# Gated windowed cross-attention with residual, then routed expert mixing, over eight batches

A Trainium2 kernel in raw Bass, and a series of changes to it. Each change is traced through the code, then its result is given.

The kernel walks 64 units of 256 columns (eight batches of eight) through a software pipeline whose queue order comes from the slot numbers in SLOTS: a unit stage recurs every 16 slots, a batch stage every 128. The tensor engine does projections, scores, transposes and mixing; the scalar engine does exp, Gelu and the high halves; the vector and GpSimd engines do reductions, residuals and the low halves. Seven PSUM banks form a ring: `take` hands each product, except those kept in `PR` such as the router logits, the bank that is scheduled free earliest, together with the semaphore count of that bank's last reader. Writers wait for that count, and all other hand-overs between engines are explicit semaphore waits. Norm statistics live in `ln1` (two copies) and `ln2`.

## The inputs

The reference program's inputs, by name, type and shape:

~~~text
x: float32 [8, 512, 2048]
ctx_4096: float32 [8, 512, 2048]
mask_Bx1x4096_ff1: float32 [8, 1, 2048]
g_xattn: float32 [1]
g_ffn: float32 [1]
L0_xattn_Wq: float32 [256, 512]
L0_xattn_bq: float32 [256]
L0_xattn_Wk: float32 [256, 512]
L0_xattn_bk: float32 [256]
L0_xattn_Wv: float32 [256, 512]
L0_xattn_bv: float32 [256]
L0_xattn_Wo: float32 [512, 256]
L0_xattn_bo: float32 [512]
L0_ffn_router_weight: float32 [64, 2048]
L0_ffn_router_bias: float32 [64]
L0_ffn_expert_bias: float32 [64, 2048]
~~~

## The kernel

This version passes the check below. Parts that the changes do not touch are left out, as marked.

~~~python
from contextlib import ExitStack
import concourse.bass as bass
from concourse import mybir
F32 = mybir.dt.float32
F32R = mybir.dt.float32r
BF16 = mybir.dt.bfloat16
F16 = mybir.dt.float16
ALU = mybir.AluOpType
ACT = mybir.ActivationFunctionType
AX = mybir.AxisListType
NB, D, S = 8, 512, 2048
DT = D // 128
E = 256
H, DH = 8, 32
W = 128
U = 256
NU = S // U
SB = S // 128
NX = 64
EPS = 1e-5
BIG = 1e9
QSCALE = 1.0 / float(DH) ** 0.5
def bf16_parts(v):
    import numpy as np
    parts, rest = [], np.float32(v)
    for _ in range(3):
        bits = np.array([rest], np.float32).view(np.uint32)
        bits = (bits + 0x7FFF + ((bits >> 16) & 1)) & np.uint32(0xFFFF0000)
        p = bits.view(np.float32)[0]
        parts.append(float(p))
        rest = np.float32(rest - p)
    return parts
SLOTS = dict(
    rows=-11.75, z32=-25.75, z_hi=-17, z_lo=-17.5, q=-11, q_ev=-12, k=-9, k_ev=-6.5,
    c_hi=-13.25, c_lo=-10.5, v=-10, v_ev=-6.75, v_gap=-5,
    S=0, top=2.75, split=5.75, MT=7.5, mt_ev=9, ST=13.5, exp=16.25, DEN=18.25, PV=20.75, rc=19, on=21,
    gelu=24, mg=5, ot_hi=25.5, ot_lo=29.25, WO=30, WO_gap=1.5, xt=32, x1=35.25, bn2=39.5,
    h=35.75, hT=39.75, hT_gap=0.25, ht_hi=42.25, ht_lo=44.25, R=49.75,
    norm2=25.25, c_base=34.5, L=33.5, LT=35.25, c_top=35.75, c_exp=39.25, c_w=41.25, wT=43, wt_hi=43.5, wt_lo=42.5, mix=44.5, m_gap=0.25,
    sx=44.75, sx_gap=1.5, x2=46.5, rl=54.75, rl_gap=1,
    x_1=0.5, x_gap=3.75, bn1=66.75, bn1_gap=1.75, norm1=96.75,
)
G_IDENT, G_MXB = 2, 8
V_SUM, V_PICK, V_ROWS, V_SEL, V_ONES3, V_IDB, V_BQ = 3, 5, 9, 11, 12, 13, 14
V_KEEP, V_SW = 4, 6
def gated_block_kernel(nc, x, ctx, mask, g_x, g_f, wqT, wkT, wvT, woT, bq, bk, bv, bo, wrT, rb, eb, out):
    with ExitStack() as st:
        def sb(name, shape, dt=F32):
            return st.enter_context(nc.sbuf_tensor(name, shape, dt))
        def pb(name):
            return st.enter_context(nc.psum_tensor(name, [128, 512], F32))
        def sem(name):
            return st.enter_context(nc.semaphore("s_" + name))
        def f32(ap):
            return ap.bitcast(F32)
        TU = NB * NU
        TP = 2 * TU
        NC, NV, NRW, NR, NO = 2, 4, 3, 7, 3
        C = SLOTS
        X = [sb(f"X{i}", [128, DT, S]) for i in range(2)]
        wqk_hi = sb("wqk_hi", [128, DT, 2 * E], F32R)
        wqk_lo = sb("wqk_lo", [128, DT, 2 * E], F32R)
        wv_hi = sb("wv_hi", [128, DT, E], F32R)
        wv_lo = sb("wv_lo", [128, DT, E], F32R)
        wo_hi = sb("wo_hi", [128, 2, D], F32R)
        wo_lo = sb("wo_lo", [128, 2, D], F32R)
        wr2 = sb("wr2", [128, SB, 2 * NX], F32R)
        eb2 = sb("eb2", [128, S], F32R)
        z32 = sb("z32", [128, DT, U])
        z_hi = sb("z_hi", [128, DT, U], F32R)
        z_lo = sb("z_lo", [128, DT, U], F32R)
        cx = [sb(f"cx{i}", [128, DT, W]) for i in range(NC)]
        cx_hi = sb("cx_hi", [128, DT, W], F32R)
        cx_lo = sb("cx_lo", [128, DT, W], F32R)
        q32 = [sb(f"q32_{i}", [128, 2, U]) for i in range(2)]
        k32 = [sb(f"k32_{i}", [128, 2, U]) for i in range(2)]
        P = sb("P", [128, 4, 2, 2, W])
        v32 = [sb(f"v32_{i}", [128, E]) for i in range(NV)]
        mx = [sb(f"mx{i}", [128, 4, 4]) for i in range(2)]
        mr = sb("mr", [128, 4, 4])
        mxb = sb("mxb", [128, 4, 8, 4], BF16)
        mxT = [sb(f"mxT{i}", [128, W], BF16) for i in range(2)]
        sel = [sb(f"sel{i}", [128, 4, W], BF16) for i in range(NRW)]
        pick = sb("pick", [128, 5])
        ones32 = sb("ones32", [128, DH])
        o32 = [sb(f"o32_{i}", [128, 2, U]) for i in range(NO)]
        ot_hi = sb("ot_hi", [128, 2, U], F32R)
        ot_lo = sb("ot_lo", [128, 2, U], F32R)
        hc = [sb(f"hc{i}", [128, DT, U]) for i in range(2)]
        ht_hi = [sb(f"ht_hi{i}", [128, D], F32R) for i in range(2)]
        ht_lo = [sb(f"ht_lo{i}", [128, D], F32R) for i in range(2)]
        mg = [sb(f"mg{i}", [128, U]) for i in range(2)]
        ident = sb("ident", [128, 128])
        id2 = sb("id2", [128, NX])
        ones3 = sb("ones3", [128, 128], BF16)
        oneb = sb("oneb", [128, 128], BF16)
        xt = [sb(f"xt{i}", [128, 2, U]) for i in range(2)]
        cst = sb("cst", [128, 24])
        idb = sb("idb", [128, 128], BF16)
        rbb = sb("rbb", [128, NX])
        bnst = sb("bnst", [128, DT, 4, 6])
        mv = sb("mv", [128, DT, 2])
        bn2 = sb("bn2", [128, DT, 4, 6])
        mv2 = sb("mv2", [128, DT, 2])
        ln1 = [sb(f"ln1_{i}", [128, 3, DT]) for i in range(2)]
        ln2 = sb("ln2", [128, 3, DT])
        L = sb("L", [128, D])
# ... lines 108 to 114 left out
        sc = sb("sc", [128, DT, 8])
        wt_hi = sb("wt_hi", [128, DT, 128], F32R)
        wt_lo = sb("wt_lo", [128, DT, 128], F32R)
        onef = sb("onef", [128, 128])
        half = sb("half", [128, DT])
        gate = sb("gate", [128, DT])
        ring = [pb(f"ring{i}") for i in range(NR)]
        PR = pb("PR")
        BQ, BK, TG, TF, BV, BO = 0, 2, 4, 5, 6, 8
# ... lines 124 to 132 left out
        rows_d = nc.dram_tensor("rows_d", (3, 128, 128), BF16, kind="Internal").ap()
# ... lines 134 to 137 left out
        sm_small, sm_wq, sm_wk, sm_wv, sm_mT, sm_wo = (sem("w_" + n) for n in ("x", "q", "k", "v", "mT", "o"))
        sm_rb, sm_wr, sm_eb, sm_rowsd = (sem("w_" + n) for n in ("rb", "r", "eb", "rows"))
        g_set, v_set, v_w, v_m, a_w, a_tg, pe_set = (sem(n) for n in (
            "g_set", "v_set", "v_w", "v_m", "a_w", "a_tg", "pe_set"))
        x_half = [sem(f"xh{t}") for t in range(DT)]
        x_in = [[sem(f"x{i}_{t}") for t in range(DT)] for i in range(2)]
        cx_in = [sem(f"cx{i}") for i in range(NC)]
        rows_in = [sem(f"rows{i}") for i in range(NRW)]
        mg_in = [sem(f"mg{i}") for i in range(2)]
        out_done = [sem(f"out{t}") for t in range(DT)]
        bn1_v, agg1_v, neg1_v, rstd1_g = (sem(n) for n in ("bn1", "agg1", "neg1", "rstd1"))
        z32_g, zhi_a, zlo_g, qk_pe, q_a, k_v = (sem(n) for n in ("z32", "zhi", "zlo", "qk", "q", "k"))
        cxhi_a, cxlo_g, v_pe, v_a = (sem(n) for n in ("cxhi", "cxlo", "vpe", "v"))
        s_pe, mx_v, part_v, mt_pe, mt_a, st_pe, exp_a, den_pe, pv_pe, rc_v, on_v = (sem(n) for n in (
            "S", "mx", "part", "MT", "mxT", "ST", "exp", "DEN", "PV", "rc", "on"))
        gelu_a, othi_a, otlo_g, wo_pe, xt_v, x1_g = (sem(n) for n in ("gelu", "othi", "otlo", "WO", "xt", "x1"))
        bn2_v, agg2_v, neg2_v, rstd2_g, h_a, ht_pe, hthi_a, htlo_v, r_pe = (sem(n) for n in (
            "bn2", "agg2", "neg2", "rstd2", "h", "hT", "hthi", "htlo", "R"))
        l_a, lt_pe, dm_v, base_v, lg_v, t8_v, neg_v, mr_v, sel_v, ex_a, w2_v, ac_v = (sem(n) for n in (
            "L", "LT", "dm", "base", "lg", "t8", "neg", "mr", "sel", "ex", "w2", "ac"))
        wm_v, wT_pe, wthi_a, wtlo_v, mix_pe, sx_a, x2_v = (sem(n) for n in (
            "wm", "wT", "wthi", "wtlo", "mix", "sx", "x2"))
        TICKS = range(-32 * 8, 8 * (128 * (NB + 1) + 96))
        SPLIT = -48
        def due(t, lag, slots=16, count=TU):
            n, r = divmod(t - round(8 * lag), round(8 * slots))
            return (n,) if r == 0 and 0 <= n < count else ()
        def batch(t, lag):
            return due(t, 128 + lag, 128, NB)
        def x_loaded(b, t):
            return x_in[b % 2][t], 16 * (1 + 4 * (b // 2)) if b % 2 == 0 else 16 * 4 * (b // 2 + 1)
        def out_value(b):
            return 16 * 4 * (b + 1)
        block = st.enter_context(nc.Block())
        free = [(-10 ** 6, i, None, 0) for i in range(NR)]
        bank_of = {}
        def take(key, t, held, freed_by, n):
            at, i, last_reader, k = min(free)
            free.remove((at, i, last_reader, k))
            bank_of[key] = i, last_reader, k
            free.append((t + round(8 * held), i, freed_by, n))
        for t in TICKS:
            for u in due(t, C["S"]):
                for g in range(4):
                    take(("S", 4 * u + g), t, C["top"] - C["S"] + g / 8, mx_v, 4 * u + g + 1)
            for u in due(t, C["q"]):
                take(("q", u), t, C["q_ev"] - C["q"], q_a, u + 1)
            for u in due(t, C["k"]):
                take(("k", u), t, C["k_ev"] - C["k"], k_v, u + 1)
            for w in range(2):
                for u in due(t, (8 + C["v_gap"]) * w + C["v"]):
                    take(("v", 2 * u + w), t, C["v_ev"] - C["v"], v_a, 2 * u + w + 1)
            for u in due(t, C["MT"]):
                take(("MT", u), t, C["mt_ev"] - C["MT"], mt_a, u + 1)
            for u in due(t, C["ST"]):
                for g in range(4):
                    take(("ST", 4 * u + g), t, C["exp"] - C["ST"] + g / 2, exp_a, 4 * u + g + 1)
            for u in due(t, C["DEN"]):
                take(("DEN", u), t, C["rc"] - C["DEN"], rc_v, u + 1)
            for u in due(t, C["PV"]):
                take(("PV", u), t, C["on"] - C["PV"], on_v, u + 1)
            for j in range(2):
                for u in due(t, C["WO"] + C["WO_gap"] * j):
                    take(("WO", 2 * u + j), t, C["xt"] - C["WO"], xt_v, 2 * u + j + 1)
            for a in range(2):
                for u in due(t, C["hT"] + C["hT_gap"] * a):
                    take(("hT", 2 * u + a), t, C["ht_lo"] - C["hT"], htlo_v, 2 * u + a + 1)
            for b in batch(t, C["LT"]):
                take(("LT", b), t, C["c_top"] - C["LT"], lg_v, b + 1)
            for b in batch(t, C["wT"]):
                take(("wT", b), t, C["wt_lo"] - C["wT"], wtlo_v, b + 1)
            for i in range(16):
                for b in batch(t, C["mix"] + C["m_gap"] * i):
                    take(("mix", b * 16 + i), t, C["x2"] - C["mix"], x2_v, b * 16 + i + 1)
        def bank(kind, n):
            return ring[bank_of[kind, n][0]]
        @block.tensor
        def _(e):
            def keep_on(o, n):
                for _ in range(n):
                    e.matmul(o, wqk_hi[:, 0, 0:128], eb2[:, 0:512], True, True)
            def project(u, kind):
                _, freed, n = bank_of["qk"[kind], u]
                if freed:
                    e.wait_ge(freed, n)
                if u == 0:
                    e.wait_ge(v_w, kind + 1)
                if kind == 0:
                    e.wait_ge(zhi_a, u + 1)
                    e.wait_ge(zlo_g, u + 1)
                for m in range(2):
                    o = bank("qk"[kind], u)[:, m * U:(m + 1) * U]
                    cols = slice(kind * E + m * 128, kind * E + (m + 1) * 128)
                    for t in range(DT):
                        e.matmul(o, wqk_hi[:, t, cols], z_hi[:, t, :], t == 0, False)
                        e.matmul(o, wqk_lo[:, t, cols], z_hi[:, t, :], False, False)
                        last = e.matmul(o, wqk_hi[:, t, cols], z_lo[:, t, :], False, t == DT - 1)
                last.then_inc(qk_pe, 1)
            def v_mm(p):
                _, freed, n = bank_of["v", p]
                if freed:
                    e.wait_ge(freed, n)
                if p == 0:
                    e.wait_ge(v_w, 3)
                e.wait_ge(cxhi_a, p + 1)
                e.wait_ge(cxlo_g, p + 1)
                o = bank("v", p)[:, 0:E]
                for k in range(DT):
                    e.matmul(o, cx_hi[:, k, :], wv_hi[:, k, :], k == 0, False)
                    e.matmul(o, cx_hi[:, k, :], wv_lo[:, k, :], False, False)
                    last = e.matmul(o, cx_lo[:, k, :], wv_hi[:, k, :], False, k == DT - 1)
                last.then_inc(v_pe, 1)
            def scores(u):
                if u == 0:
                    e.wait_ge(v_set, V_ONES3)
                e.wait_ge(q_a, u + 1)
# ... lines 254 to 270 left out
            def turn_max(u):
                _, freed, n = bank_of["MT", u]
                if freed:
                    e.wait_ge(freed, n)
                if u == 0:
                    e.wait_ge(v_set, V_IDB)
                if u == TU - 1:
                    keep_on(bank("MT", u)[:], 14)
                e.wait_ge(part_v, 4 * (u + 1))
                e.transpose(bank("MT", u)[:, 0:W // 2].bitcast(BF16), mxb[:].rearrange("p g k w -> p (g k w)"),
                            idb[:]).then_inc(mt_pe, 1)
            def scores_turned(u):
                if u == TU - 1:
                    _, freed, n = bank_of["ST", 4 * u]
                    e.wait_ge(freed, n)
                    keep_on(bank("ST", 4 * u)[:], 5)
                e.wait_ge(mt_a, u + 1)
                for w in range(2):
                    for m in range(2):
                        for g in range(4):
                            if w == 0 and m == 0:
                                _, freed, n = bank_of["ST", 4 * u + g]
                                if freed:
                                    e.wait_ge(freed, n)
                            head = slice(32 * g, 32 * g + 32)
                            o = bank("ST", 4 * u + g)[:, (2 * m + w) * W:(2 * m + w + 1) * W]
                            e.matmul(o, sel[u % NRW][head, 2 * m + w, :], mxT[u % 2][head, :], w == 0 and m == 0, False)
                for w in range(2):
                    cols = slice(w * W, (w + 1) * W)
                    for m in range(2):
                        for g in range(4):
                            head = slice(32 * g, 32 * g + 32)
                            o = bank("ST", 4 * u + g)[:, (2 * m + w) * W:(2 * m + w + 1) * W]
                            last = e.matmul(o, k32[u % 2][head, m, cols], q32[u % 2][head, m, cols], False, w == 1 and m == 1)
                last.then_inc(st_pe, 1)
            def sums(u):
                _, freed, n = bank_of["DEN", u]
                if freed:
                    e.wait_ge(freed, n)
                e.wait_ge(exp_a, 4 * (u + 1))
                for g in range(4):
                    last = e.matmul(bank("DEN", u)[32 * g:32 * g + 32, :], ones32[:], P[:, g, :, :, :].rearrange("p m w i -> p (m w i)"), True, True)
                last.then_inc(den_pe, 1)
# ... lines 314 to 345 left out
            def r_turn(u, a):
                n = 2 * u + a
                _, freed, k = bank_of["hT", n]
                if freed:
                    e.wait_ge(freed, k)
                if a == 0:
                    if u >= TU - 2:
                        keep_on(bank("hT", n)[:], 8 if u == TU - 2 else 16)
                    e.wait_ge(h_a, u + 1)
                for t in range(DT):
                    last = e.transpose(bank("hT", n)[:, t * 128:(t + 1) * 128], hc[u % 2][:, t, a * 128:(a + 1) * 128], ident[:])
                last.then_inc(ht_pe, 1)
            def r_mm(u, a):
                n = 2 * u + a
                b, c = divmod(u, NU)
                if n == 0:
                    e.wait_ge(v_w, 6)
                    e.wait_ge(v_m, V_SW)
                if c == 0 and a == 0 and b:
                    e.wait_ge(l_a, b)
                e.wait_ge(htlo_v, n + 1)
                e.matmul(PR[:], wr2[:, 2 * c + a, :], ht_hi[a][:], c == 0 and a == 0, False)
                e.matmul(PR[:], wr2[:, 2 * c + a, :], ht_lo[a][:], False, c == NU - 1 and a == 1).then_inc(r_pe, 1)
            def c_turn(b):
                _, freed, k = bank_of["LT", b]
                if freed:
                    e.wait_ge(freed, k)
                if b == NB - 1:
                    keep_on(bank("LT", b)[:], 3)
                e.wait_ge(l_a, b + 1)
                for t in range(DT):
                    last = e.matmul(bank("LT", b)[:, t * NX:(t + 1) * NX], L[:, t * 128:(t + 1) * 128], id2[:], True, True)
                last.then_inc(lt_pe, 1)
            def w_turn(b):
                _, freed, k = bank_of["wT", b]
                if freed:
                    e.wait_ge(freed, k)
                if b == NB - 1:
                    keep_on(bank("wT", b)[:], 20)
                e.wait_ge(w2_v, b + 1)
                for t in range(DT):
                    last = e.transpose(bank("wT", b)[:, t * 128:(t + 1) * 128], w2[:, t, :, :].rearrange("p a x -> p (a x)"), ident[:])
                last.then_inc(wT_pe, 1)
            def mix(b, t, c):
                i = (b * DT + t) * 4 + c
                _, freed, k = bank_of["mix", i]
                if freed:
                    e.wait_ge(freed, k)
                if t == 0 and c == 0:
                    if b == 0:
                        e.wait_ge(v_w, 7)
                    if b == NB - 1:
                        keep_on(bank("mix", i)[:], 5)
                    e.wait_ge(wtlo_v, b + 1)
                cols = slice(c * 512, (c + 1) * 512)
                e.matmul(bank("mix", i)[:], wt_hi[:, t, :], eb2[:, cols], True, False)
                e.matmul(bank("mix", i)[:], wt_lo[:, t, :], eb2[:, cols], False, True).then_inc(mix_pe, 1)
            for t in TICKS:
                if t == SPLIT:
# ... lines 405 to 442 left out
        def _(e):
            def load_ctx(p):
                b, w = divmod(p, S // W)
                if p >= NC:
                    e.wait_ge(cxlo_g, p - NC + 1)
                e.dma_start(cx[p % NC][:], cv[b][:, :, w * W:(w + 1) * W]).then_inc(cx_in[p % NC], 16)
            def load_weight(u):
                b, c = divmod(u, NU)
                if u >= 2:
                    e.wait_ge(xt_v, 2 * (u - 1))
                e.dma_start(mg[u % 2][:], mflat[b:b + 1, c * U:(c + 1) * U].to_broadcast([128, U])).then_inc(mg_in[u % 2], 16)
            def load_rows(u):
                if u >= NRW:
                    e.wait_ge(st_pe, u - NRW + 1)
                elif u == 0:
                    e.wait_ge(sm_rowsd, 16)
                    e.wait_ge(v_set, V_SEL)
                for g in range(4):
                    e.dma_start(sel[u % NRW][32 * g + 12:32 * g + 15, :, :].rearrange("k (m w) i -> k m (w i)", m=2),
                                rows_d[:, 2 * u:2 * u + 2, :].rearrange("k w i -> k (w i)").unsqueeze(1).to_broadcast(
                                    [3, 2, U])).then_inc(rows_in[u % NRW], 16)
            def load_x(b, t, c):
                if b >= 2:
                    e.wait_ge(out_done[t], out_value(b - 2))
                e.dma_start(X[b % 2][:, t, c * 512:(c + 1) * 512],
                            xv[b, t, :, c * 512:(c + 1) * 512]).then_inc(x_in[b % 2][t], 16)
            def store(b, t, c):
                e.wait_ge(x2_v, (b * DT + t) * 4 + c + 1)
                e.dma_start(ov[b, t, :, c * 512:(c + 1) * 512], X[b % 2][:, t, c * 512:(c + 1) * 512]).then_inc(out_done[t], 16)
# ... lines 472 to 511 left out
        def _(e):
            def z_high(u):
                if u:
                    e.wait_ge(qk_pe, 2 * u)
                e.wait_ge(z32_g, u + 1)
                e.activation(z_hi[:], z32[:], ACT.Copy).then_inc(zhi_a, 1)
            def q_full(u):
                if u >= 2:
                    e.wait_ge(st_pe, u - 1)
                if u == 0:
                    e.wait_ge(v_set, V_BQ)
                e.wait_ge(qk_pe, 2 * u + 1)
                e.activation(q32[u % 2][:, 0, :], bank("q", u)[:, 0:U], ACT.Identity, bias=cst[:, BQ:BQ + 1])
                e.activation(q32[u % 2][:, 1, :], bank("q", u)[:, U:2 * U], ACT.Identity,
                             bias=cst[:, BQ + 1:BQ + 2]).then_inc(q_a, 1)
            def c_high(p):
                if p:
                    e.wait_ge(v_pe, p)
                e.wait_ge(cx_in[p % NC], 16 * (p // NC + 1))
                e.activation(cx_hi[:], cx[p % NC][:], ACT.Copy).then_inc(cxhi_a, 1)
            def v_full(p):
                if p >= NV and p % 2 == 0:
                    e.wait_ge(pv_pe, (p - NV) // 2 + 1)
                e.wait_ge(v_pe, p + 1)
                e.activation(v32[p % NV][:], bank("v", p)[:, 0:E], ACT.Copy).then_inc(v_a, 1)
            def max_turned(u):
                if u >= 2:
                    e.wait_ge(st_pe, u - 1)
                e.wait_ge(mt_pe, u + 1)
                e.activation(mxT[u % 2][:], bank("MT", u)[:, 0:W // 2].bitcast(BF16), ACT.Copy).then_inc(mt_a, 1)
            def expo(u):
                if u:
                    e.wait_ge(pv_pe, u)
                e.wait_ge(st_pe, u + 1)
                for g in range(4):
                    e.activation(P[:, g, :, :, :].rearrange("p m w i -> p (m w i)"), bank("ST", 4 * u + g)[:], ACT.Exp).then_inc(exp_a, 1)
            def gelu(u):
                e.wait_ge(on_v, u + 1)
                for m in range(2):
                    last = e.activation(o32[u % NO][:, m, :], o32[u % NO][:, m, :], ACT.Gelu, bias=cst[:, BV + m:BV + m + 1])
                last.then_inc(gelu_a, 1)
            def o_high(u):
                if u:
                    e.wait_ge(wo_pe, 2 * u)
                e.wait_ge(gelu_a, u + 1)
                e.activation(ot_hi[:], o32[u % NO][:], ACT.Copy).then_inc(othi_a, 1)
            def r_full(u):
                b, c = divmod(u, NU)
                if u >= 2:
                    e.wait_ge(ht_pe, 2 * (u - 1))
                e.wait_ge(x1_g, 2 * (u + 1))
                for t in range(DT):
                    last = e.activation(hc[u % 2][:, t, :], X[b % 2][:, t, c * U:(c + 1) * U], ACT.Identity,
                                        bias=ln1[b % 2][:, 0, t:t + 1])
                last.then_inc(h_a, 1)
            def r_high(u, a):
                n = 2 * u + a
                if u:
                    e.wait_ge(r_pe, n - 1)
                e.wait_ge(ht_pe, n + 1)
                e.activation(ht_hi[a][:], bank("hT", n)[:], ACT.Copy).then_inc(hthi_a, 1)
            def c_logits(b):
                if b:
                    e.wait_ge(lt_pe, b)
                e.wait_ge(r_pe, 2 * NU * (b + 1))
                e.activation(L[:], PR[:], ACT.Copy).then_inc(l_a, 1)
            def c_exp(b):
                e.wait_ge(neg_v, b + 1)
                for t in range(DT):
                    last = e.activation(ex[:, t, :], lg[:, t, :], ACT.Exp, bias=sc[:, t, 0:1], accum_out=sc[:, t, 1:2])
                last.then_inc(ex_a, 1)
            def w_high(b):
                if b:
                    e.wait_ge(mix_pe, 16 * b)
                e.wait_ge(wT_pe, b + 1)
                e.activation(wt_hi[:], bank("wT", b)[:].rearrange("p (q t) -> p q t", q=DT), ACT.Copy).then_inc(wthi_a, 1)
            def scale_x(b, t):
                if t == 0:
                    e.wait_ge(ac_v, b + 1)
                    e.wait_ge(h_a, NU * (b + 1))
                xs = X[b % 2][:, t, :]
                e.activation(xs, xs, ACT.Identity, bias=sc[:, t, 7:8], scale=sc[:, t, 6:7]).then_inc(sx_a, 1)
# ... lines 594 to 648 left out
        def _(e):
            def k_full(u):
                if u >= 2:
                    e.wait_ge(st_pe, u - 1)
                e.wait_ge(qk_pe, 2 * u + 2)
                e.tensor_tensor(k32[u % 2][:], bank("k", u)[:].rearrange("p (m i) -> p m i", m=2),
                                cst[:, BK:BK + 2].unsqueeze(2).to_broadcast([128, 2, U]), ALU.add).then_inc(k_v, 1)
            def top(u):
                if u >= 2:
                    e.wait_ge(part_v, 4 * (u - 1))
                e.wait_ge(s_pe, u + 1)
                for g in range(4):
                    e.tensor_reduce(mx[u % 2][:, g, :], bank("S", 4 * u + g)[:].rearrange("p (k j) -> p k j", k=4), AX.X,
                                    ALU.max).then_inc(mx_v, 1)
            def split(u):
                if u:
                    e.wait_ge(mt_pe, u)
# ... lines 666 to 675 left out
            def invert(u):
                if u >= NO:
                    e.wait_ge(otlo_g, u - NO + 1)
                e.wait_ge(den_pe, u + 1)
                e.reciprocal(o32[u % NO][:], bank("DEN", u)[:].rearrange("p (m i) -> p m i", m=2)).then_inc(rc_v, 1)
            def divide(u):
                e.wait_ge(pv_pe, u + 1)
                e.wait_ge(rc_v, u + 1)
                e.tensor_tensor(o32[u % NO][:], bank("PV", u)[:].rearrange("p (m i) -> p m i", m=2), o32[u % NO][:], ALU.mult).then_inc(on_v, 1)
            def weigh_out(u, j):
                n = 2 * u + j
                if n >= 2:
                    e.wait_ge(x1_g, n - 1)
                if j == 0:
                    e.wait_ge(mg_in[u % 2], 16 * (u // 2 + 1))
                e.wait_ge(wo_pe, n + 1)
                for q_ in range(2):
                    t = 2 * j + q_
                    last = e.scalar_tensor_tensor(out=xt[j][:, q_, :], in0=bank("WO", n)[:, q_ * U:(q_ + 1) * U],
                                                  scalar=cst[:, BO + t:BO + t + 1], in1=mg[u % 2][:], op0=ALU.add, op1=ALU.mult)
                last.then_inc(xt_v, 1)
            def stats2(b, r):
                if b and r == 0:
                    e.wait_ge(agg2_v, DT * b)
                e.wait_ge(x1_g, 2 * (b * NU + 2 * r + 2))
                for t in range(DT):
                    e.bn_stats(bn2[:, t, r, :], X[b % 2][:, t, r * 512:(r + 1) * 512]).then_inc(bn2_v, 1)
            def norm2(b):
                e.wait_ge(bn2_v, 16 * (b + 1))
                for t in range(DT):
                    e.bn_aggr(mv2[:, t, :], bn2[:, t, :, :].rearrange("p a c -> p (a c)")).then_inc(agg2_v, 1)
                if b:
                    e.wait_ge(ac_v, b)
                e.wait_ge(agg2_v, DT * (b + 1))
                e.tensor_scalar(ln2[:, 0, :], mv2[:, :, 0], -1.0, None, ALU.mult).then_inc(neg2_v, 1)
                e.tensor_scalar(ln2[:, 1, :], mv2[:, :, 1], EPS, None, ALU.add).then_inc(neg2_v, 1)
                e.wait_ge(neg2_v, 2 * b + 1)
                e.tensor_tensor(dm[:], ln2[:, 0, :], ln1[b % 2][:, 0, :], ALU.subtract).then_inc(dm_v, 1)
            def r_low(u, a):
                n = 2 * u + a
                if u:
                    e.wait_ge(r_pe, n - 1)
                e.wait_ge(hthi_a, n + 1)
                e.tensor_tensor(ht_lo[a][:], bank("hT", n)[:], f32(ht_hi[a][:]), ALU.subtract).then_inc(htlo_v, 1)
            def c_base(b):
                if b == 0:
                    e.wait_ge(sm_rb, 16)
                    e.wait_ge(sm_small, 96)
                e.wait_ge(dm_v, 3 * b + 1)
                e.wait_ge(rstd2_g, b + 1)
                e.tensor_tensor(dm[:], dm[:], ln2[:, 2, :], ALU.mult).then_inc(dm_v, 1)
                e.tensor_scalar(gate[:], ln2[:, 2, :], cst[:, TF:TF + 1], None, ALU.mult).then_inc(dm_v, 1)
                e.wait_ge(dm_v, 3 * b + 2)
                for t in range(DT):
                    last = e.scalar_tensor_tensor(out=lr[:, t, :], in0=swb[:], scalar=dm[:, t:t + 1], in1=rbb[:],
                                                  op0=ALU.mult, op1=ALU.add)
                last.then_inc(base_v, 1)
            def c_top(b):
                e.wait_ge(base_v, b + 1)
                e.wait_ge(lt_pe, b + 1)
                for t in range(DT):
                    last = e.scalar_tensor_tensor(out=lg[:, t, :], in0=bank("LT", b)[:, t * NX:(t + 1) * NX],
                                                  scalar=ln2[:, 2, t:t + 1], in1=lr[:, t, :], op0=ALU.mult, op1=ALU.add)
                last.then_inc(lg_v, 1)
                e.wait_ge(lg_v, b + 1)
                for t in range(DT):
                    last = e.max(t8[:, t, :], lg[:, t, :])
# ... lines 743 to 752 left out
            def c_weights(b):
                e.wait_ge(ex_a, b + 1)
                e.reciprocal(sc[:, :, 3:4], sc[:, :, 1:2]).then_inc(wm_v, 1)
                e.wait_ge(sel_v, b + 1)
                e.tensor_tensor(ex[:], ex[:], lr[:], ALU.mult).then_inc(wm_v, 1)
                if b:
                    e.wait_ge(wT_pe, b)
                e.wait_ge(wm_v, 5 * b + 2)
                e.tensor_tensor(w2[:], ex[:].unsqueeze(2).to_broadcast([128, DT, 2, NX]),
                                sc[:, :, 3:4].unsqueeze(3).to_broadcast([128, DT, 2, NX]), ALU.mult).then_inc(w2_v, 1)
                e.tensor_reduce(sc[:, :, 2:3], ex[:], AX.X, ALU.add).then_inc(wm_v, 1)
                e.wait_ge(wm_v, 5 * b + 3)
                e.tensor_tensor(sc[:, :, 5:6], sc[:, :, 2:3], sc[:, :, 3:4], ALU.mult).then_inc(wm_v, 1)
                e.wait_ge(wm_v, 5 * b + 4)
                e.wait_ge(dm_v, 3 * b + 3)
                e.tensor_tensor(sc[:, :, 5:6], sc[:, :, 5:6], gate[:].unsqueeze(2), ALU.mult).then_inc(wm_v, 1)
                e.wait_ge(wm_v, 5 * b + 5)
                e.tensor_scalar(sc[:, :, 6:7], sc[:, :, 5:6], 1.0, None, ALU.add)
                e.tensor_tensor(sc[:, :, 7:8], sc[:, :, 5:6], ln2[:, 0, :].unsqueeze(2), ALU.mult).then_inc(ac_v, 1)
            def w_low(b):
                if b:
                    e.wait_ge(mix_pe, 16 * b)
                e.wait_ge(wthi_a, b + 1)
                e.tensor_tensor(wt_lo[:], bank("wT", b)[:].rearrange("p (q t) -> p q t", q=DT), f32(wt_hi[:]),
                                ALU.subtract).then_inc(wtlo_v, 1)
            def add_mix(b, t, c):
                i = (b * DT + t) * 4 + c
                xs = X[b % 2][:, t, c * 512:(c + 1) * 512]
                if c == 0:
                    e.wait_ge(sx_a, b * DT + t + 1)
                e.wait_ge(mix_pe, i + 1)
                e.tensor_tensor(xs, xs, bank("mix", i)[:], ALU.add).then_inc(x2_v, 1)
            def input_stats(b, t, r):
                if b == 0 and r == 0:
                    e.wait_ge(x_half[t], 16)
                if r == (0 if b else 2):
                    if b and t == 0:
                        e.wait_ge(agg1_v, DT * b)
                    xl, k = x_loaded(b, t)
                    e.wait_ge(xl, k)
                e.bn_stats(bnst[:, t, r, :], X[b % 2][:, t, r * 512:(r + 1) * 512]).then_inc(bn1_v, 1)
            def input_norm(b):
                ln = ln1[b % 2]
                e.wait_ge(bn1_v, 16 * (b + 1))
                if b:
                    e.wait_ge(rstd1_g, b)
                if b >= 2:
                    e.wait_ge(dm_v, 3 * (b - 1))
                    e.wait_ge(h_a, NU * (b - 1))
                for t in range(DT):
                    e.bn_aggr(mv[:, t, :], bnst[:, t, :, :].rearrange("p a c -> p (a c)")).then_inc(agg1_v, 1)
                e.wait_ge(agg1_v, DT * (b + 1))
                e.tensor_scalar(ln[:, 0, :], mv[:, :, 0], -1.0, None, ALU.mult).then_inc(neg1_v, 1)
                e.tensor_scalar(ln[:, 1, :], mv[:, :, 1], EPS, None, ALU.add).then_inc(neg1_v, 1)
            e.memset(oneb[:], 1.0).then_inc(v_set, 1)
            e.memset(ones32[:], 1.0).then_inc(v_set, 1)
            e.memset(onef[:], 1.0).then_inc(v_set, 1)
            e.wait_ge(g_set, G_IDENT)
            e.tensor_reduce(pick[:, 0:4], ident[:].rearrange("p (g k w) -> p w g k", g=4, k=8)[:, :, :, 0:3], AX.XY,
                            ALU.add).then_inc(v_set, 1)
            e.tensor_reduce(pick[:, 4:5], ident[:].rearrange("p (g k) -> p g k", g=4)[:, :, 12:15], AX.XY,
                            ALU.add).then_inc(v_set, 1)
            e.wait_ge(v_set, V_PICK)
            for k in range(4):
                e.tensor_scalar(sel[0][:, k, :], oneb[:], pick[:, k:k + 1], -1.0, ALU.mult, ALU.mult).then_inc(v_set, 1)
            e.wait_ge(v_set, V_ROWS)
            for i in range(1, NRW):
                e.tensor_copy(sel[i][:], sel[0][:]).then_inc(v_set, 1)
            e.tensor_scalar(ones3[:], oneb[:], pick[:, 4:5], None, ALU.mult).then_inc(v_set, 1)
            e.tensor_copy(idb[:], ident[:]).then_inc(v_set, 1)
            e.wait_ge(sm_mT, 16)
            e.tensor_scalar(mneg, mT, 0.0, 1.0, ALU.is_gt, ALU.subtract).then_inc(v_m, 1)
            e.wait_ge(v_m, 1)
            for k, part in enumerate(bf16_parts(BIG)):
                e.tensor_scalar(keep[:, k, :], mneg, part, None, ALU.mult).then_inc(v_m, 1)
            for t in range(DT):
                for r in range(4):
                    input_stats(0, t, r)
            input_norm(0)
            ln = ln1[0]
            e.wait_ge(rstd1_g, 1)
            for t in range(DT):
                last = e.tensor_scalar(z32[:, t, :], X[0][:, t, 0:U], ln[:, 0, t:t + 1], ln[:, 2, t:t + 1], ALU.add, ALU.mult)
            last.then_inc(z32_g, 1)
            e.wait_ge(a_w, 1)
            e.scalar_tensor_tensor(out=wqk_lo[:, :, 0:E], in0=wst[:, :, 0:E], scalar=QSCALE, in1=f32(wqk_hi[:, :, 0:E]),
                                   op0=ALU.mult, op1=ALU.subtract).then_inc(v_w, 1)
            e.wait_ge(zhi_a, 1)
            e.tensor_tensor(z_lo[:], z32[:], f32(z_hi[:]), ALU.subtract).then_inc(zlo_g, 1)
            e.wait_ge(a_w, 2)
            e.tensor_tensor(wqk_lo[:, :, E:2 * E], wst[:, :, E:2 * E], f32(wqk_hi[:, :, E:2 * E]), ALU.subtract).then_inc(v_w, 1)
            e.wait_ge(sm_small, 96)
            e.tensor_scalar(cst[:, BQ:BQ + 2], cst[:, BQ:BQ + 2], QSCALE, None, ALU.mult).then_inc(v_set, 1)
            e.wait_ge(a_w, 3)
            e.tensor_tensor(wv_lo[:], wvst, f32(wv_hi[:]), ALU.subtract).then_inc(v_w, 1)
            for t in TICKS:
                if t == SPLIT:
# ... lines 850 to 860 left out
                    e.scalar_tensor_tensor(out=eb2[NX:128, :], in0=ebst[NX:128, :], scalar=cst[NX:128, TF:TF + 1],
                                           in1=f32(eb2[NX:128, :]), op0=ALU.mult, op1=ALU.subtract).then_inc(v_w, 1)
                for u in due(t, C["top"]):
                    top(u)
                    if u == TU - 1:
                        split(u)
                for u in due(t, C["split"]):
                    if u < TU - 1:
                        split(u)
                for u in due(t, C["k_ev"]):
                    k_full(u)
                for u in due(t, C["rc"]):
                    invert(u)
                for u in due(t, C["on"]):
                    divide(u)
                for j in range(2):
                    for u in due(t, C["xt"] + C["WO_gap"] * j):
                        weigh_out(u, j)
                for u in due(t, C["bn2"]):
                    if u % 2:
                        stats2(u // NU, u % NU // 2)
                for b in batch(t, C["norm2"]):
                    norm2(b)
                for a in range(2):
                    for u in due(t, C["ht_lo"] + C["hT_gap"] * a):
                        r_low(u, a)
                for b in batch(t, C["c_base"]):
                    c_base(b)
                for b in batch(t, C["c_top"]):
                    c_top(b)
                for b in batch(t, C["c_w"]):
                    c_weights(b)
                for b in batch(t, C["wt_lo"]):
                    w_low(b)
                for i in range(16):
# ... lines 896 to 903 left out
        def _(e):
            def z_full(u):
                b, c = divmod(u, NU)
                ln = ln1[b % 2]
                e.wait_ge(rstd1_g, b + 1)
                e.wait_ge(zlo_g, u)
                for t in range(DT):
                    last = e.tensor_scalar(z32[:, t, :], X[b % 2][:, t, c * U:(c + 1) * U], ln[:, 0, t:t + 1],
                                           ln[:, 2, t:t + 1], ALU.add, ALU.mult)
                last.then_inc(z32_g, 1)
            def z_low(u):
                e.wait_ge(qk_pe, 2 * u)
                e.wait_ge(zhi_a, u + 1)
                e.tensor_tensor(z_lo[:], z32[:], f32(z_hi[:]), ALU.subtract).then_inc(zlo_g, 1)
            def c_low(p):
                if p:
                    e.wait_ge(v_pe, p)
                e.wait_ge(cxhi_a, p + 1)
                e.tensor_tensor(cx_lo[:], cx[p % NC][:], f32(cx_hi[:]), ALU.subtract).then_inc(cxlo_g, 1)
            def add_x(u, j):
                b, c = divmod(u, NU)
                xs = X[b % 2][:, 2 * j:2 * j + 2, c * U:(c + 1) * U]
                e.wait_ge(xt_v, 2 * u + j + 1)
                e.tensor_tensor(xs, xs, xt[j][:], ALU.add).then_inc(x1_g, 1)
            def o_low(u):
                e.wait_ge(othi_a, u + 1)
                e.tensor_tensor(ot_lo[:], o32[u % NO][:], f32(ot_hi[:]), ALU.subtract).then_inc(otlo_g, 1)
            def norm2(b):
                e.wait_ge(neg2_v, 2 * (b + 1))
                e.tensor_tensor(ln2[:, 2, :], ln2[:, 1, :], half[:], ALU.pow).then_inc(rstd2_g, 1)
            def input_norm(b):
                ln = ln1[b % 2]
                e.wait_ge(neg1_v, 2 * (b + 1))
                e.tensor_tensor(ln[:, 2, :], ln[:, 1, :], half[:], ALU.pow).then_inc(rstd1_g, 1)
# ... lines 938 to 973 left out
def kernel(x, ctx_4096, mask_Bx1x4096_ff1, g_xattn, g_ffn, L0_xattn_Wq, L0_xattn_bq, L0_xattn_Wk, L0_xattn_bk,
# ... lines 975 to 979 left out
    def c(a):
        return np.ascontiguousarray(np.asarray(a))
# ... lines 982 to 990 left out
    args = [nc.dram_tensor("in_" + n, a.shape, mybir.dt.from_np(a.dtype), kind="ExternalInput").ap()
            for n, a in arrays.items()]
    args.append(nc.dram_tensor("out_y", (NB, D, S), F32, kind="ExternalOutput").ap())
# ... lines 994 to 997 left out
~~~

## The check

Each version is built for the chip and then run in the instruction-level simulator with its race detector on. The run must end, and the outputs must be finite and agree with the reference within bounds. A version can fail by a data race (a PSUM bank conflict among them), a semaphore race, a deadlock, NaN or inf, wrong values, a read of memory that it has not written, or a refusal by the build. The simulator fills memory that was never written with NaN and refuses most reads of bytes that still belong to an earlier tile.

## Change 1, to the kernel above

This one passes the check and is taken as given; a later change starts from it.

~~~diff
--- before.py
+++ after.py
@@ -31,14 +31,14 @@
         rest = np.float32(rest - p)
     return parts
 SLOTS = dict(
-    rows=-11.75, z32=-25.75, z_hi=-17, z_lo=-17.5, q=-11, q_ev=-12, k=-9, k_ev=-6.5,
-    c_hi=-13.25, c_lo=-10.5, v=-10, v_ev=-6.75, v_gap=-5,
-    S=0, top=2.75, split=5.75, MT=7.5, mt_ev=9, ST=13.5, exp=16.25, DEN=18.25, PV=20.75, rc=19, on=21,
-    gelu=24, mg=5, ot_hi=25.5, ot_lo=29.25, WO=30, WO_gap=1.5, xt=32, x1=35.25, bn2=39.5,
-    h=35.75, hT=39.75, hT_gap=0.25, ht_hi=42.25, ht_lo=44.25, R=49.75,
-    norm2=25.25, c_base=34.5, L=33.5, LT=35.25, c_top=35.75, c_exp=39.25, c_w=41.25, wT=43, wt_hi=43.5, wt_lo=42.5, mix=44.5, m_gap=0.25,
-    sx=44.75, sx_gap=1.5, x2=46.5, rl=54.75, rl_gap=1,
-    x_1=0.5, x_gap=3.75, bn1=66.75, bn1_gap=1.75, norm1=96.75,
+    rows=-11.75, z32=-25.25, z_hi=-17.5, z_lo=-17, q=-10, q_ev=-11, k=-9, k_ev=-6.5,
+    c_hi=-13.25, c_lo=-10, v=-9.5, v_ev=-6.25, v_gap=-4.25,
+    S=1, top=2.75, split=5.75, MT=7.25, mt_ev=8.25, ST=10.5, exp=16, DEN=19.75, PV=20.75, rc=19, on=21,
+    gelu=24, mg=5, ot_hi=25.5, ot_lo=27.75, WO=30, WO_gap=1.5, xt=31.75, x1=35.25, bn2=39.5,
+    h=35.75, hT=39.75, hT_gap=0.25, ht_hi=43.75, ht_lo=43.25, R=47.5,
+    norm2=29.25, c_base=34.5, L=33.25, LT=35.25, c_top=36.25, c_exp=39.25, c_w=41.25, wT=41, wt_hi=43.5, wt_lo=42.5, mix=44.5, m_gap=0.25,
+    sx=44.75, sx_gap=1.5, x2=46.25, rl=55.75, rl_gap=1,
+    x_1=0.5, x_gap=3.75, bn1=68.5, bn1_gap=1.75, norm1=97,
 )
 G_IDENT, G_MXB = 2, 8
 V_SUM, V_PICK, V_ROWS, V_SEL, V_ONES3, V_IDB, V_BQ = 3, 5, 9, 11, 12, 13, 14
~~~

## Change 2, to the kernel above

~~~diff
--- before.py
+++ after.py
@@ -797,7 +797,7 @@
                 if b:
                     e.wait_ge(rstd1_g, b)
                 if b >= 2:
-                    e.wait_ge(dm_v, 3 * (b - 1))
+                    e.wait_ge(dm_v, 2 * (b - 1))
                     e.wait_ge(h_a, NU * (b - 1))
                 for t in range(DT):
                     e.bn_aggr(mv[:, t, :], bnst[:, t, :, :].rearrange("p a c -> p (a c)")).then_inc(agg1_v, 1)
~~~

The change lowers the dm_v count that input_norm waits for, when b is at least 2, from 3 * (b - 1) to 2 * (b - 1). Two things are to be checked: whether norm2(b - 2) has finished reading ln1[b % 2] before input_norm(b) rewrites it for every b, and whether the dm_v waits in c_base stand ahead of that rewrite in the vector queue.

`dm_v` rises three times a batch: once in `norm2`, twice in `c_base`. The subtraction in `norm2(b - 2)` that reads `ln1[b % 2][:, 0, :]` brings it to 3(b - 2) + 1 = 3b - 5. The new wait asks for 2b - 2. That covers the read at b = 2 (2 against 1) and b = 3 (4 against 4), but not at b = 4 (6 against 7) or b = 7 (12 against 16). From b = 4 the order must come from elsewhere.

It comes from the wait above it. `bn1_v` at 16 * (b + 1) needs `input_stats` of batch b, hence its loads. `load_x(b, t, c)` waits for `out_value(b - 2)`, `store` for `x2_v`, `add_mix` for `sx_a`, `scale_x` for `ac_v` at b - 1. `c_weights(b - 2)` raises that only after `dm_v` has reached 3(b - 2) + 3, the old count in full. So `c_base(b - 2)`, whose waits are 3b - 5 and 3b - 4, is finished and stands ahead of the rewrite. The scalar readers of `ln1` stay covered by `h_a`.

Verdict: it passes the check.

Result: the version passed the check.

## Change 3, to the kernel above

~~~diff
--- before.py
+++ after.py
@@ -203,7 +203,7 @@
                 for u in due(t, C["hT"] + C["hT_gap"] * a):
                     take(("hT", 2 * u + a), t, C["ht_lo"] - C["hT"], htlo_v, 2 * u + a + 1)
             for b in batch(t, C["LT"]):
-                take(("LT", b), t, C["c_top"] - C["LT"], lg_v, b + 1)
+                take(("LT", b), t, C["c_top"] - C["LT"], dm_v, 2 * b + 2)
             for b in batch(t, C["wT"]):
                 take(("wT", b), t, C["wt_lo"] - C["wT"], wtlo_v, b + 1)
             for i in range(16):
~~~

The change makes the next holder of the LT bank wait for dm_v to reach 2 * b + 2, in place of lg_v reaching b + 1. Two things are to be checked: whether dm_v at that count implies that c_top(b) has read bank("LT", b), and whether the tensor queue's other waits order that bank's next write behind c_top(b).

`norm2(b)` brings `dm_v` to 3b + 1 and `c_base(b)` to 3b + 3. The count 2b + 2 is the first increment of `c_base(0)` when b = 0, and no later than that of `norm2(b)` when b is 1 or more (4 against 4, 16 against 22). `c_top(b)` reads the bank after all of these, so the count does not imply its reads.

Counting slots from 128(b + 1), the bank returns to `free` at 35.75. The other six carry 33.75 to 35.125 and go to PV, q, v, k, MT and the first hT. The second hT, at 40, gets it: `r_turn(8 * (b + 1), 1)`, for b up to 6.

Ahead of that, at 39.5, `turn_max` waits on `part_v` to transpose `mxb`. `split`, guarded by `mt_pe` against the previous transpose of `mxb`, fills it from the vector queue at 37.75. `c_top` at 35.75 precedes it and blocks on `e.wait_ge(lg_v, b + 1)` after its four reads. For b = 7 the unit streams have ended, and `w_turn(7)` waits on `w2_v` behind `c_top(7)`.

Verdict: it passes the check.

Result: the version passed the check.

## Change 4, on top of change 1

~~~diff
--- before.py
+++ after.py
@@ -797,7 +797,7 @@
                 if b:
                     e.wait_ge(rstd1_g, b)
                 if b >= 2:
-                    e.wait_ge(dm_v, 3 * (b - 1))
+                    e.wait_ge(dm_v, 2 * (b - 1))
                     e.wait_ge(h_a, NU * (b - 1))
                 for t in range(DT):
                     e.bn_aggr(mv[:, t, :], bnst[:, t, :, :].rearrange("p a c -> p (a c)")).then_inc(agg1_v, 1)
~~~

In the retimed schedule, the change lowers input_norm's dm_v wait for b of at least 2 from 3 * (b - 1) to 2 * (b - 1). Two things are to be checked: whether the vector queue still places c_base(b - 2) and its dm_v waits ahead of input_norm(b), and whether every read of ln1[b % 2] by norm2(b - 2) ends before the rewrite.

Counting slots from 128(b - 1), `norm2(b - 2)` now stands at 29.25 and `c_base(b - 2)` at 34.5. `c_base(b - 2)` waits for `dm_v` at 3b - 5 and 3b - 4. `input_norm(b)` opens with `bn1_v` at 16 * (b + 1), so batch b must be in `X[b % 2]`. `load_x` for it waits on `out_done[t]` of batch b - 2; those stores wait on `x2_v`, `add_mix` on `sx_a`, and `scale_x(b - 2, 0)` on `ac_v` at b - 1. `c_weights(b - 2)` gives that count behind `e.wait_ge(dm_v, 3 * b + 3)`, here 3b - 3, which only the second increment of `c_base(b - 2)` supplies. Hence `c_base(b - 2)` is ahead of `input_norm(b)`; the links are semaphore counts, which slot numbers do not alter.

`norm2(b - 2)` reads `ln1[b % 2]` in one instruction, which raises `dm_v` to 3b - 5. The lowered wait, 2b - 2, falls short of that from b = 4 on (6 against 7). The first `dm_v` wait of `c_base(b - 2)` asks for exactly 3b - 5 on the same queue, so the read is complete before `input_norm(b)` writes.

Verdict: it passes the check.

Result: the version passed the check.
